# A change to a kernel

A Trainium2 kernel in raw Bass. Each change is traced through the code before it is run; then its result is given, and at the end why.

## The inputs

From the reference program:

~~~python
kernel_name = 'mk_adj_seq_d4_adj_r2_502f45'
~~~

The reference program's inputs, by name, type and shape:

~~~text
x: float32 [32, 256, 256]
adj: float32 [32, 256, 256]
L0_gnn_Wq: float32 [256, 256]
L0_gnn_bq: float32 [256]
L0_gnn_Wk: float32 [256, 256]
L0_gnn_bk: float32 [256]
L0_gnn_Wv: float32 [256, 256]
L0_gnn_bv: float32 [256]
L0_gnn_Wo: float32 [256, 256]
L0_gnn_bo: float32 [256]
L0_gnn_gamma: float32 [256]
L0_gnn_beta: float32 [256]
L1_gnn_W_q: float32 [256, 256]
L1_gnn_b_q: float32 [256]
L1_gnn_W_k: float32 [256, 256]
L1_gnn_b_k: float32 [256]
L1_gnn_W_v: float32 [256, 256]
L1_gnn_b_v: float32 [256]
L1_gnn_w_g: float32 [512]
L1_gnn_b_g: float32 []
L2_gnn_W_fc: float32 [256, 256]
L2_gnn_b_fc: float32 [256]
L2_gnn_w_q: float32 [256, 1]
L2_gnn_b_q: float32 [1]
L2_gnn_w_k: float32 [256, 1]
L2_gnn_b_k: float32 [1]
L3_gnn_Wq: float32 [256, 256]
L3_gnn_bq: float32 [256]
L3_gnn_Wk: float32 [256, 256]
L3_gnn_bk: float32 [256]
L3_gnn_Wv: float32 [256, 256]
L3_gnn_bv: float32 [256]
L3_gnn_Wo: float32 [256, 256]
L3_gnn_bo: float32 [256]
L3_gnn_gamma: float32 [256]
L3_gnn_beta: float32 [256]
~~~

## The kernel

This version passes the check below. Parts that the changes do not touch are left out, as marked.

~~~python
from contextlib import ExitStack
import concourse.bass as bass
from concourse import mybir
F32 = mybir.dt.float32
F32R = mybir.dt.float32r
BF16 = mybir.dt.bfloat16
ALU = mybir.AluOpType
ACT = mybir.ActivationFunctionType
AX_X = mybir.AxisListType.X
P = 128
LAYERS = 4
MHA_LAYERS = (0, 1, 3)
LN_LAYERS = (0, 3)
WT_LAYERS = (1, 3)
GAT = 2
GROUP = 8
RING = 6
NQK = 4
NVF = 4
NFP = 5
NLG = 4
LN_EPS = 1e-5
LOG_EPS = 1e-9
ADJ_MIN = 1e-8
MASKED = -1e30
KEPT = 1e38
NEG_BIG = -1e9
SLOPE = 0.01
K_LO, K_HI, Q_HI, Q_LO = range(4)
WEIGHTS = ("q0", "k0", "v0", "q1", "k1", "v1", "fc", "q3", "k3", "v3")
WIDER = ("v1", "fc")
PE, ACTE, DVE, POOL, SP = "pe", "act", "dve", "pool", "sp"
MHA_PLAN0 = {
    "T": {PE: [-0.473], ACTE: [-0.446], DVE: [-0.471]},
    "Q": {PE: [0.225], ACTE: [0.226], DVE: [0.227]},
    "P": {PE: [1.069], ACTE: [1.165], DVE: [1.986]},
    "V": {PE: [2.402], ACTE: [2.931], DVE: [2.849]},
# ... lines 38 to 47 left out
    "PC": {POOL: [4.559]},
}
MHA_PLAN1 = {
    "T": {PE: [-0.473], ACTE: [-0.446], DVE: [-0.471]},
    "Q": {PE: [0.225], ACTE: [0.226], DVE: [0.227]},
    "P": {PE: [1.069], ACTE: [1.165], DVE: [1.986]},
    "V": {PE: [2.402], ACTE: [2.931], DVE: [2.849]},
# ... lines 55 to 91 left out
    "Y": {DVE: [23.009], ACTE: [24.118], POOL: [23.516]},
}
FIRST_PLAN = {
    "LX": {SP: [-6.376]},
    "LR": {SP: [-4.102]},
    "PR": {POOL: [-3.153]},
}
LAST_PLAN = {
    "OUT": {SP: [24]},
}
GAT_PLAN = {
# ... lines 103 to 113 left out
PITCH = {0: (4, 4), 1: (4, 4), 2: (4.5, 4.5), 3: (4, 4)}
GAT_START, LAST_START = 15, 23
class Item:
    def __init__(self, group, layer, slot):
        self.group, self.l, self.slot = group, layer, slot
        self.batch = group * GROUP + slot
        self.mha, self.ln = layer in MHA_LAYERS, layer in LN_LAYERS
    def place(self, k, start, ahead):
        self.k, self.start = k, start
        self.mi = sum(i.mha for i in ahead)
        self.li = sum(i.ln for i in ahead)
        self.gi = sum(i.l == GAT for i in ahead)
        self.i0 = sum(i.l == 0 for i in ahead)
        self.i1 = sum(i.l == 1 for i in ahead)
        self.wi = sum(i.l in WT_LAYERS for i in ahead)
        self.ar = sum(i.l in (0, GAT) for i in ahead)
def all_items(batches):
    keyed = []
    for group in range(batches // GROUP):
        for layer, at in enumerate((0, GROUP, GAT_START, LAST_START)):
            for slot in range(GROUP):
                keyed.append((group, at + slot, layer, Item(group, layer, slot)))
    items = [x[-1] for x in sorted(keyed, key=lambda x: x[:3])]
    start = 0.0
    for k, i in enumerate(items):
        i.place(k, start, items[:k])
        start += PITCH[i.l][i.slot % 2]
    return items
# ... lines 142 to 151 left out
            at.append((-0.05 if n < 3 else 1.55 + (n - 3), 0, n, engine, "I", items[0]))
    at.sort(key=lambda x: x[:5])
    return {engine: [(stage, i, c) for _, _, c, e, stage, i in at if e == engine] for engine in (PE, ACTE, DVE, POOL, SP)}
GX_STAGES = {"T": "x", "Q": "q", "P": "k", "V": "v", "M": "m", "K": "kb", "W": "pt", "C": "av"}
def gnn_stack(nc, x, adj, adj_t, w, out):
    B, N, D = x.shape
    H, DH = 8, D // 8
    T = N // P
    C = D // P
    G = P // DH
    SCALE = 1.0 / float(DH) ** 0.5
    CH = C * T
    assert N == 2 * P and D == 2 * P
    items = all_items(B)
    order = schedule(items)
    mha = [i for i in items if i.mha]
    gats = [i for i in items if i.l == GAT]
    items_l0 = [i for i in items if i.l == 0]
    items_l1 = [i for i in items if i.l == 1]
    at = {(i.group, i.l, i.slot): i for i in items}
    gx_use, gx_list, sc_use, sc_list, ring_use, ring_list = {}, [], {}, [], {}, []
    pe_place = {(stage, i.k, c): n for n, (stage, i, c) in enumerate(order[PE])}
    def plan_gx(what, i):
        gx_use[what, i.k] = len(gx_list)
        gx_list.append((what, i))
    for stage, i, c in order[PE]:
        if stage == "V" and i.l == 1:
            plan_gx("va", i)
            plan_gx("vb", i)
        elif stage in GX_STAGES:
            plan_gx(GX_STAGES[stage], i)
            if stage == "P" and i.l == 1:
                plan_gx("ca", i)
        elif stage == "F":
            plan_gx("f", i)
        elif stage == "G":
            plan_gx(f"fp{c}", i)
        if stage in ("S", "E"):
            sc_use[stage, i.k, c] = len(sc_list)
            sc_list.append((stage, i, c))
        if stage == "E":
            for t in range(T):
                ring_use[i.k, T * c + t] = len(ring_list)
                ring_list.append((i, T * c + t))
    def in_order(one, other):
        assert pe_place[one] < pe_place[other], (one, other)
    for i in items:
        if i.k >= 2:
            j = items[i.k - 2]
            in_order(("V", j.k, 0) if j.mha else ("G", j.k, T - 1), ("T", i.k, 0))
    for n, i in enumerate(mha):
        if n >= NQK:
            in_order(("E", mha[n - NQK].k, C - 1), ("Q", i.k, 0))
        if n >= NVF:
# ... lines 206 to 211 left out
        j, d = ring_list[n]
        in_order(("A", j.k, d), ("E", i.k, c // T))
    for n, i in enumerate(items_l1[2:]):
        in_order(("S", items_l1[n].k, C - 1), ("P", i.k, 0))
    for n, i in enumerate(gats):
        if n >= NFP:
            in_order(("C", gats[n - NFP].k, 0), ("G", i.k, 0))
# ... lines 219 to 226 left out
    with ExitStack() as ctx:
        def sb(name, shape, dt=F32):
            return ctx.enter_context(nc.sbuf_tensor(name, shape, dt))
        def sem(name):
            return ctx.enter_context(nc.semaphore(name))
        def sbs(name, n, shape, dt=F32):
            return [sb(f"{name}{j}", shape, dt) for j in range(n)]
        def sems(name, n):
            return [sem(f"{name}{j}") for j in range(n)]
        gx = [ctx.enter_context(nc.psum_tensor(f"gx{j}", [P, 512], F32)) for j in range(2)]
        od = [ctx.enter_context(nc.psum_tensor(f"od{j}", [P, 512], F32)) for j in range(C)]
        sc = ctx.enter_context(nc.psum_tensor("sc", [P, G, T * N], F32))
        w_hi = {n: sb(f"wh_{n}", [P, C, D + 2 * (n in WIDER)], F32R) for n in WEIGHTS}
        w_lo = {n: sb(f"wl_{n}", [P, C, D + 2 * (n in WIDER)], F32R) for n in WEIGHTS}
        w_o = {l: sb(f"wo{l}", [P, C, D]) for l in LN_LAYERS}
        cr_hi, cr_lo = sb("cr_hi", [P, C, P], F32R), sb("cr_lo", [P, C, P], F32R)
        b_col = {n: sb(f"bc_{n}", [P, C]) for n in ("q0", "k0", "q1", "k1", "q3", "k3")}
        ln_row = {n: sb(f"lr_{n}", [P, D]) for n in ("g0", "g3", "e0", "e3")}
        fc_row = sb("fc_row", [P, D + 2])
        b_qk2 = sb("b_qk2", [P, 2])
        bg_row = sb("bg_row", [P, 2])
        eps_col = sb("eps_col", [P, 1])
        log_eps_col = sb("log_eps_col", [P, 1])
        row_sel = sb("row_sel", [P, 1])
        b_out = {l: sb(f"bo{l}", [P, D]) for l in MHA_LAYERS}
        ident_r = sb("ident_r", [P, P], F32R)
        ident = ident_r[:].bitcast(F32)
        ident_b = sb("ident_b", [P, P], BF16)
        ones_r = sb("ones_r", [P, P], F32R)
        ones = ones_r[:].bitcast(F32)
        pick = sb("pick", [P, C, P], F32R)
        xs = sb("xs", [P, GROUP, T, D])
        xt_hi = sbs("xt_hi", 2, [P, C, N], F32R)
        xt_lo = sbs("xt_lo", 2, [P, C, N], F32R)
        qk = sbs("qk", NQK, [P, 4, C, N], F32R)
        vf = sbs("vf", NVF, [P, T, D + 2])
# ... lines 263 to 266 left out
        negm = sbs("negm", 2, [P, C, T, G])
        negp = sbs("negp", 2, [P, T, P], F32R)
        m_rows = sbs("m_rows", 2, [P, N], F32R)
        c_rows = sbs("c_rows", 2, [P, N], F32R)
        gate_a = sbs("gate_a", 2, [P, T])
        rden = sbs("rden", C, [P, N])
        rden8 = sbs("rden8", C, [P, N // DH])
# ... lines 274 to 296 left out
        w_plain, w_first = sem("w_plain"), sem("w_first")
        w_hi_set, w_lo_set = sem("w_hi_set"), sem("w_lo_set")
        consts_set, cols_set, pick_set = sem("consts_set"), sem("cols_set"), sem("pick_set")
        rows_set, fc_set, cw_set = sem("rows_set"), sem("fc_set"), sem("cw_set")
        rep_set, folded, b_out_set, xb_set = sem("rep_set"), sem("folded"), sem("b_out_set"), sem("xb_set")
        gx_full = sems("gx_full", 2)
        s_full, e_full, av_done = sem("s_full"), sem("e_full"), sem("av_done")
        x_loaded, stored = sems("x_loaded", GROUP), sems("stored", GROUP)
        adjr_loaded, adjc_loaded = sems("adjr_loaded", 3), sems("adjc_loaded", 3)
        xt_hi_set, xt_lo_set = sem("xt_hi_set"), sem("xt_lo_set")
        qk_hi_set, qk_lo_set = sem("qk_hi_set"), sem("qk_lo_set")
        c_hi_set, c_lo_set, gate_set = sem("c_hi_set"), sem("c_lo_set"), sem("gate_set")
        v_set, set_aside, maxed, shifted, negp_set = sem("v_set"), sem("set_aside"), sem("maxed"), sem("shifted"), sem("negp_set")
        neg_hi_set, m_set, ident_set = sem("neg_hi_set"), sem("m_set"), sem("ident_set")
        exped, weighted = sem("exped"), sem("weighted")
# ... lines 312 to 319 left out
        def gx_of(what, i):
            return gx[gx_use[what, i.k] % 2]
        def gx_sem(what, i):
            return gx_full[gx_use[what, i.k] % 2]
        def gx_count(what, i):
            return gx_use[what, i.k] // 2 + 1
        def v_count(i):
            return i.mi + i.i1 + 1 + (i.l == 1)
        def gx_emptied(what, i):
            old, j = gx_list[gx_use[what, i.k] - 2]
            return {"x": (xt_lo_set, j.k + 1), "q": (qk_lo_set, 4 * j.mi + 2), "k": (qk_lo_set, 4 * j.mi + 4),
                    "ca": (c_lo_set, j.i1 + 1), "v": (v_set, v_count(j)), "va": (v_set, v_count(j) - 1), "vb": (v_set, v_count(j)), "m": (m_set, j.mi + 1),
                    "f": (f_set, j.mi + 1), "fp0": (fp_set, 2 * j.gi + 1), "fp1": (fp_set, 2 * j.gi + 2),
                    "kb": (lg_set, j.gi + 1), "pt": (p2t_set, j.gi + 1), "av": (x_gat_set, j.gi + 1)}[old]
        def sc_emptied(stage, i, c):
            old, j, d = sc_list[sc_use[stage, i.k, c] - 1]
            if old == "S":
                return (maxed, CH * j.mi + T * d + 1), (set_aside, C * j.mi + d + 1)
            return (exped, CH * j.mi + T * d + T),
        def x_ready(i):
            if i.l == 0:
                return x_loaded[i.slot], 16 * (i.group + 1)
            j = at[i.group, i.l - 1, i.slot]
            return (x_ln_set, j.li + 1) if j.ln else (f_set, j.mi + 1) if j.mha else (x_gat_set, j.gi + 1)
        def ring_slot(i, c):
            return ring_use[i.k, c] % RING
        def terms(hi_a, lo_a, hi_b, lo_b):
            return ((hi_a, hi_b), (hi_a, lo_b), (lo_a, hi_b))
        x_all = x.rearrange("b (t p) d -> b p t d", p=P)
        adj_all = adj.rearrange("b (t p) j -> b p t j", p=P)
        adj_t_all = adj_t.rearrange("b (t p) i -> b p t i", p=P)
        out_all = out.rearrange("b (t p) d -> b p t d", p=P)
        first_plain = [(b_col["q0"][:], w["bq0"]), (b_col["k0"][:], w["bk0"])]
# ... lines 353 to 360 left out
        plain += [(b_qk2[:, j:j + 1], w[n].to_broadcast([P, 1])) for j, n in enumerate(("bq2", "bk2"))]
        plain += [(bg_row[:], w["bg"].rearrange("k o -> o k").to_broadcast([P, 2]))]
        FC_STEPS = 2 * (C + 1) + 1
        CONSTS = 8
        ROW_STEPS = 11
        PICK_STEPS = 1 + 3 * G
        CW_STEPS = 2 * C
        block = ctx.enter_context(nc.Block())
        @block.sync
        def _(sp):
            def load_weight(n):
                name = WEIGHTS[n]
                sp.dma_start(staged[name][:, :, 0:D], w[name].rearrange("(c p) e -> p c e", p=P))\
                    .then_inc(w_raw[n], 16)
                if name == "v1":
                    sp.dma_start(staged[name][:, :, D:D + 2], w["g1"].rearrange("p (c k) -> p c k", c=C)).then_inc(w_raw[n], 16)
            rows_of = [a for a in items if a.l in (0, GAT)]
            for s, i, c in order[SP]:
                if s == "LX":
                    if i.k == GROUP - 1:
                        sp.wait_ge(w_lo_set, len(WEIGHTS))
                    if i.group:
                        sp.wait_ge(stored[i.slot], 16 * i.group)
                    sp.dma_start(xs[:, i.slot], x_all[i.batch]).then_inc(x_loaded[i.slot], 16)
                    if i.k == 0:
                        for dst, src in first_plain:
                            sp.dma_start(dst, src).then_inc(w_first, 16)
                        for n in range(3):
                            load_weight(n)
                elif s == "LR":
                    if i.ar >= 3:
                        j = rows_of[i.ar - 3]
                        if j.l == 0:
                            sp.wait_ge(mask_r_set, j.i0 + 1)
                        else:
                            sp.wait_ge(lg_set, j.gi + 1)
                    sp.dma_start(adj_r[i.ar % 3][:], adj_all[i.batch]).then_inc(adjr_loaded[i.ar % 3], 16)
                    if i.k == 0:
                        for dst, src in plain:
                            sp.dma_start(dst, src).then_inc(w_plain, 16)
                        for n in range(3, len(WEIGHTS)):
                            load_weight(n)
                elif s == "LC":
                    if i.mi >= 3:
                        j = mha[i.mi - 3]
                        if j.l == 0:
                            sp.wait_ge(masked_p, CH * j.i0 + CH)
                        else:
                            sp.wait_ge(weighted, CH * j.wi + CH)
                    sp.dma_start(adj_c[i.mi % 3][:], adj_t_all[i.batch]).then_inc(adjc_loaded[i.mi % 3], 16)
                elif s == "OUT":
                    sp.wait_ge(x_ln_set, i.li + 1)
                    sp.dma_start(out_all[i.batch], xs[:, i.slot]).then_inc(stored[i.slot], 16)
            for slot in range(GROUP):
                sp.wait_ge(stored[slot], 16 * (B // GROUP))
        @block.gpsimd
        def _(pool):
            pool.memset(eye0, 0.0).then_inc(consts_set, 1)
            pool.memset(ones, 1.0).then_inc(consts_set, 1)
            pool.memset(eps_col[:], LN_EPS).then_inc(consts_set, 1)
            pool.memset(log_eps_col[:], LOG_EPS).then_inc(consts_set, 1)
            pool.wait_ge(consts_set, 4)
            pool.affine_select(out=eye0, in_=eye0, compare_op=ALU.not_equal, fill=1.0, base=0,
                               pattern=[[-1, P]], channel_multiplier=1).then_inc(consts_set, 1)
            pool.wait_ge(consts_set, 5)
            pool.tensor_copy(ident_b[:], eye0).then_inc(consts_set, 1)
            for n in range(2):
                pool.memset(negp[n][:].bitcast(F32), 0.0).then_inc(consts_set, 1)
            pool.memset(cr_hi[:].bitcast(F32), 0.0).then_inc(rows_set, 1)
            pool.memset(cr_lo[:].bitcast(F32), 0.0).then_inc(rows_set, 1)
            pool.memset(row_sel[:], 0.0).then_inc(rows_set, 1)
            for g in range(G):
                pool.wait_ge(rows_set, 3 + g)
                pool.memset(row_sel[DH * g:DH * g + 2], -1.0).then_inc(rows_set, 1)
            pool.wait_ge(rows_set, 3 + G)
            for g in range(G):
                if g:
                    pool.wait_ge(rows_set, 3 + G + g)
                pool.memset(row_sel[DH * g:DH * g + 1], 0.0).then_inc(rows_set, 1)
            pool.wait_ge(rows_set, ROW_STEPS)
            flat_pick = pick[:].bitcast(F32)
            pool.memset(flat_pick, 0.0).then_inc(pick_set, 1)
            n = 1
            for rows, h, value in ((2, 0, 1.0), (4, 1, 1.0), (2, 1, 0.0)):
                for g in range(G):
                    pool.wait_ge(pick_set, n)
                    pool.memset(flat_pick[DH * g:DH * g + rows, h, :], value).then_inc(pick_set, 1)
                    n += 1
            pool.wait_ge(pick_set, PICK_STEPS)
# ... lines 450 to 454 left out
            def diagonal(buf):
                return buf[:].rearrange("p t (s n) -> p (t s) n", s=T)[:, 0:2 * T:T + 1, :]
            pool.wait_ge(ident_set, 1)
            eye = ident.unsqueeze(1).to_broadcast([P, T, P])
            for s, i, c in order[POOL]:
                if s == "PR":
# ... lines 461 to 469 left out
                    else:
                        pool.tensor_scalar(buf[:], buf[:], 1.0, -NEG_BIG, ALU.subtract, ALU.mult).then_inc(nb_set, 1)
                elif s == "XB":
                    if i.k == 0:
                        pool.wait_ge(b_out_set, 1)
                        pool.wait_ge(w_plain, 16 * len(plain))
                    pool.wait_ge(xt_lo_set, i.k + 1)
                    pool.tensor_tensor(xs[:, i.slot], xs[:, i.slot], b_out[i.l][:].unsqueeze(1).to_broadcast([P, T, D]), ALU.add)\
                        .then_inc(xb_set, 1)
                elif s == "PC":
                    buf = adj_c[i.mi % 3]
                    pool.wait_ge(adjc_loaded[i.mi % 3], 16 * (i.mi // 3 + 1))
                    if i.l == 0:
                        pool.tensor_tensor(diagonal(buf), diagonal(buf), eye, ALU.add).then_inc(eyed_c, 1)
                        pool.wait_ge(eyed_c, i.i0 + 1)
                        pool.tensor_scalar(buf[:], buf[:], 0.0, KEPT, ALU.is_gt, ALU.mult).then_inc(wt_set, 1)
                    elif i.l == 1:
# ... lines 487 to 505 left out
        def _(pe):
            def project(dst, stat, mov, first=True):
                for c in range(C):
                    for n, (st, mv_) in enumerate(terms(stat[0], stat[1], mov[0], mov[1])):
                        mm = pe.matmul(dst, st(c), mv_(c), start=(first and c == 0 and n == 0), stop=(c == C - 1 and n == 2))
                return mm
            def fold_biases():
                pe.wait_ge(w_plain, 16 * len(plain))
                pe.wait_ge(rep_set, C)
                for n, l in enumerate(LN_LAYERS):
                    dst = od[0][:, n * D:(n + 1) * D]
                    pe.matmul(dst, ones[0:1, :], bo_row[l], start=True, stop=False)
                    for h in range(C):
                        mm = pe.matmul(dst, bv_rep[l][:, h, :], w_o[l][:, h, :], start=False, stop=(h == C - 1))
                mm.then_inc(folded, 1)
            pe.wait_ge(consts_set, CONSTS)
            pe.wait_ge(ident_set, 1)
            for s, i, c in order[PE]:
# ... lines 524 to 534 left out
                elif s in "QP":
# ... lines 536 to 541 left out
                    if gx_use[what, i.k] >= 2:
                        pe.wait_ge(*gx_emptied(what, i))
                    wh, wl = w_hi[name], w_lo[name]
                    for m in range(C):
                        mm = project(gx_of(what, i)[:, m * N:(m + 1) * N],
                                     [lambda h, m=m: wh[:, h, m * P:(m + 1) * P],
                                      lambda h, m=m: wl[:, h, m * P:(m + 1) * P]],
                                     [lambda h: xh[:, h, :], lambda h: xl[:, h, :]])
                    mm.then_inc(gx_sem(what, i), 1)
                    if s == "P" and i.l == 1:
                        if newcomer:
                            pe.wait_ge(cw_set, CW_STEPS)
                        pe.wait_ge(*gx_emptied("ca", i))
                        project(gx_of("ca", i)[:, 0:N], [lambda h: cr_hi[:, h, :], lambda h: cr_lo[:, h, :]],
                                [lambda h: xh[:, h, :], lambda h: xl[:, h, :]]).then_inc(gx_sem("ca", i), 1)
                elif s == "V":
                    name = f"v{i.l}"
                    if newcomer:
                        pe.wait_ge(w_lo_set, WEIGHTS.index(name) + 1)
                    wh, wl = w_hi[name], w_lo[name]
                    if i.l != 1:
                        pe.wait_ge(*gx_emptied("v", i))
                    for t in range(T):
                        what = "v" if i.l != 1 else "vb" if t else "va"
# ... lines 566 to 576 left out
                elif s in "SE":
                    if i.k == 0 and s == "S" and c == 0:
                        fold_biases()
                    if c == 0:
                        if s == "S":
                            pe.wait_ge(qk_lo_set, 4 * i.mi + 4)
                            if i.l == 0:
                                pe.wait_ge(mask_r_set, i.i0 + 1)
                            if i.l == 1:
                                pe.wait_ge(c_lo_set, i.i1 + 1)
                        else:
                            pe.wait_ge(m_set, i.mi + 1)
                    if sc_use[s, i.k, c]:
                        for emptied in sc_emptied(s, i, c):
# ... lines 591 to 605 left out
                    for t in range(T):
# ... lines 607 to 612 left out
                        if extra is not None:
                            for g in range(G):
                                rows = slice(DH * g, DH * g + depth)
                                mm = pe.matmul(sc[:, g, t * N:(t + 1) * N], spread[rows, :], extra[rows, :],
                                               start=False, stop=True, skip_group_check=masked)
                    mm.then_inc(s_full if s == "S" else e_full, 1)
                elif s == "M":
                    pe.wait_ge(negp_set, i.mi + 1)
                    pe.wait_ge(*gx_emptied("m", i))
                    for n in range(T):
                        mm = pe.matmul(gx_of("m", i)[:, n * P:(n + 1) * P], negp[i.mi % 2][:, n, :], ident_r[:],
                                       start=True, stop=True)
                    mm.then_inc(gx_sem("m", i), 1)
                elif s == "A":
                    t, grp = c % T, c // T
# ... lines 628 to 674 left out
                    mm.then_inc(gx_sem("kb", i), 1)
# ... lines 676 to 683 left out
                    mm.then_inc(gx_sem("pt", i), 1)
# ... lines 685 to 693 left out
                    mm.then_inc(gx_sem("av", i), 1)
        @block.scalar
        def _(act):
            def split(n):
                name = WEIGHTS[n]
                act.wait_ge(w_raw[n], 32 if name == "v1" else 16)
                if name == "fc":
                    act.wait_ge(fc_set, FC_STEPS)
                act.activation(w_hi[name][:], staged[name][:, :, 0:D + 2 * (name in WIDER)], ACT.Copy,
                               scale=SCALE if name[0] == "q" else 1.0).then_inc(w_hi_set, 1)
            split(0)
            for s, i, c in order[ACTE]:
                newcomer = i.group == 0 and i.slot == 0
                if s == "I":
                    split(c)
                elif s == "T":
                    act.wait_ge(gx_sem("x", i), gx_count("x", i))
                    act.activation(xt_hi[i.k % 2][:].rearrange("p c n -> p (c n)"), gx_of("x", i)[:], ACT.Copy)\
                        .then_inc(xt_hi_set, 1)
                elif s in "QP" and i.mha:
                    what, slot = ("q", Q_HI) if s == "Q" else ("k", K_HI)
                    if newcomer:
                        act.wait_ge(cols_set, 1 if i.l == 0 else 3)
                        act.wait_ge(w_first, 32)
                    act.wait_ge(gx_sem(what, i), gx_count(what, i))
                    for h in range(C):
                        act.activation(qk[i.mi % NQK][:, slot, h, :], gx_of(what, i)[:, h * N:(h + 1) * N], ACT.Identity,
                                       bias=b_col[f"{what}{i.l}"][:, h:h + 1]).then_inc(qk_hi_set, 1)
                    if s == "P" and i.l == 1:
                        act.wait_ge(gx_sem("ca", i), gx_count("ca", i))
                        act.activation(c_rows[i.i1 % 2][:], gx_of("ca", i)[:, 0:N], ACT.Copy).then_inc(c_hi_set, 1)
                elif s == "V" and i.l == 1:
                    for t, what in enumerate(("va", "vb")):
                        act.wait_ge(gx_sem(what, i), gx_count(what, i))
                        act.activation(vf[i.mi % NVF][:, t, :], gx_of(what, i)[:, 0:D + 2], ACT.Copy).then_inc(v_set, 1)
                elif s == "V":
                    act.wait_ge(gx_sem("v", i), gx_count("v", i))
                    act.activation(vf[i.mi % NVF][:, :, 0:D], gx_of("v", i)[:].rearrange("p (t d) -> p t d", t=T), ACT.Copy)\
                        .then_inc(v_set, 1)
                elif s == "S":
                    act.wait_ge(s_full, C * i.mi + c + 1)
                    if i.mi or c:
                        act.wait_ge(maxed, CH * i.mi + T * c)
                    act.activation(aside[:], sc[:, 0:2, :], ACT.Copy).then_inc(set_aside, 1)
                elif s == "M":
                    act.wait_ge(gx_sem("m", i), gx_count("m", i))
                    act.activation(m_rows[i.mi % 2][:], gx_of("m", i)[:, 0:N], ACT.Copy)\
                        .then_inc(m_set, 1)
                elif s == "E":
                    if i.k == 0 and c == 0:
                        act.wait_ge(b_out_set, 1)
                        act.wait_ge(w_lo_set, len(WEIGHTS))
                    act.wait_ge(e_full, C * i.mi + c + 1)
                    for t in range(T):
# ... lines 748 to 775 left out
                    act.wait_ge(gx_sem("pt", i), gx_count("pt", i))
                    act.activation(buf[:, 512:1024], gx_of("pt", i)[:], ACT.Copy).then_inc(p2t_set, 1)
        @block.vector
        def _(dve):
            def split(n):
                name = WEIGHTS[n]
                dve.wait_ge(w_hi_set, n + 1)
                dve.scalar_tensor_tensor(out=w_lo[name][:], in0=staged[name][:, :, 0:D + 2 * (name in WIDER)],
                                         scalar=SCALE if name[0] == "q" else 1.0, in1=w_hi[name][:].bitcast(F32),
                                         op0=ALU.mult, op1=ALU.subtract).then_inc(w_lo_set, 1)
            def extend_fc():
                dve.wait_ge(w_raw[WEIGHTS.index("fc")], 16)
                ext = staged["fc"]
                n = 0
                for j in range(2):
                    for h in range(C):
                        dve.tensor_tensor_reduce(junk, ext[:, h, 0:D], w_qk2[:, j, :], 1.0, 0.0, ALU.mult, ALU.add,
                                                 ext[:, h, D + j:D + j + 1]).then_inc(fc_set, 1)
                        n += 1
                        dve.wait_ge(fc_set, n)
                    dve.tensor_tensor_reduce(junk, fc_row[:, 0:D], w_qk2[:, j, :], 1.0, 0.0, ALU.mult, ALU.add,
                                             fc_row[:, D + j:D + j + 1]).then_inc(fc_set, 1)
                    n += 1
                    dve.wait_ge(fc_set, n)
                dve.tensor_tensor(fc_row[:, D:D + 2], fc_row[:, D:D + 2], b_qk2[:], ALU.add).then_inc(fc_set, 1)
            def spread_rows():
                for dst, src in ((cr_hi, w_hi["v1"]), (cr_lo, w_lo["v1"])):
                    for h in range(C):
                        dve.tensor_copy(dst[:, h, :].rearrange("p (g r) -> p g r", g=G)[:, :, 0:2],
                                        src[:, h, D + 1:D + 2].bitcast(F32).unsqueeze(1).to_broadcast([P, G, 2])).then_inc(cw_set, 1)
            split(0)
            dve.wait_ge(consts_set, CONSTS)
            dve.wait_ge(rows_set, ROW_STEPS)
            dve.tensor_copy(ident_r[:], eye0).then_inc(ident_set, 1)
            for s, i, c in order[DVE]:
                if s == "I":
                    if c == 3:
                        dve.wait_ge(w_plain, 16 * len(plain))
                        for l in LN_LAYERS:
                            dve.tensor_copy(bv_rep[l], bv_col[l].unsqueeze(2).to_broadcast([P, C, P])).then_inc(rep_set, 1)
                    if c == WEIGHTS.index("fc"):
                        extend_fc()
                    split(c)
                    if c == WEIGHTS.index("v1"):
                        dve.wait_ge(w_lo_set, c + 1)
                        spread_rows()
                elif s == "T":
                    dve.wait_ge(xt_hi_set, i.k + 1)
                    dve.tensor_tensor(xt_lo[i.k % 2][:].rearrange("p c n -> p (c n)"), gx_of("x", i)[:],
                                      xt_hi[i.k % 2][:].bitcast(F32).rearrange("p c n -> p (c n)"), ALU.subtract)\
                        .then_inc(xt_lo_set, 1)
                elif s in "QP" and i.mha:
                    what, hi, lo = ("q", Q_HI, Q_LO) if s == "Q" else ("k", K_HI, K_LO)
                    for h in range(C):
                        if h == 0:
                            dve.wait_ge(qk_hi_set, 4 * i.mi + (2 if s == "Q" else 4))
                        dve.scalar_tensor_tensor(out=qk[i.mi % NQK][:, lo, h, :], in0=gx_of(what, i)[:, h * N:(h + 1) * N],
                                                 scalar=b_col[f"{what}{i.l}"][:, h:h + 1],
                                                 in1=qk[i.mi % NQK][:, hi, h, :].bitcast(F32),
                                                 op0=ALU.add, op1=ALU.subtract).then_inc(qk_lo_set, 1)
                    if s == "P" and i.l == 1:
                        dve.wait_ge(c_hi_set, i.i1 + 1)
                        rows = c_rows[i.i1 % 2]
                        dve.scalar_tensor_tensor(out=rows[:], in0=rows[:].bitcast(F32), scalar=row_sel[:],
                                                 in1=gx_of("ca", i)[:, 0:N], op0=ALU.mult, op1=ALU.add).then_inc(c_lo_set, 1)
                elif s == "S":
                    if i.k == 0 and c == 0:
                        dve.wait_ge(folded, 1)
# ... lines 844 to 848 left out
                    dve.tensor_reduce(neg[:, 2:4], sc[:, 2:4, :].rearrange("p g (t n) -> p g t n", t=T), AX_X, ALU.max,
                                      negate=True).then_inc(maxed, 1)
                    dve.wait_ge(set_aside, C * i.mi + c + 1)
                    dve.tensor_reduce(neg[:, 0:2], aside[:].rearrange("p g (t n) -> p g t n", t=T), AX_X, ALU.max,
                                      negate=True).then_inc(maxed, 1)
                elif s == "U":
                    neg = negm[i.mi % 2]
                    pad = negp[i.mi % 2][:].rearrange("p t (g c r) -> p c t g r", g=G, r=2)[:, 0:C]
                    dve.wait_ge(maxed, CH * i.mi + CH)
                    if i.l == 1:
                        a = gate_a[i.i1 % 2]
                        dve.wait_ge(v_set, v_count(i))
                        dve.tensor_scalar(a[:], vf[i.mi % NVF][:, :, D], bg_row[:, 0:1], None, ALU.add).then_inc(gate_set, 1)
                        dve.wait_ge(gate_set, i.i1 + 1)
                        for t in range(T):
                            dve.tensor_scalar(neg[:, :, t, :], neg[:, :, t, :], a[:, t:t + 1], a[:, t:t + 1], ALU.subtract, ALU.add)\
# ... lines 865 to 916 left out
                    dve.wait_ge(gx_sem("kb", i), gx_count("kb", i))
                    for t in range(T):
                        sums = dve.scalar_tensor_tensor(out=buf[:, t * N:(t + 1) * N], in0=gx_of("kb", i)[:, 0:N],
                                                      scalar=fp[i.gi % NFP][:, t, D:D + 1], in1=nb[:, t, :],
                                                      op0=ALU.add, op1=ALU.add)
# ... lines 922 to 934 left out
                    dve.wait_ge(gx_sem("av", i), gx_count("av", i))
                    for t in range(T):
                        xg = dve.scalar_tensor_tensor(out=xs[:, i.slot, t, :], in0=gx_of("av", i)[:, t * D:(t + 1) * D],
                                                      scalar=r2[i.gi % 2][:, t:t + 1], in1=xs[:, i.slot, t, :],
                                                      op0=ALU.mult, op1=ALU.add)
                    xg.then_inc(x_gat_set, 1)
def kernel(**inputs):
# ... lines 942 to 944 left out
    f = {k: np.asarray(v) for k, v in inputs.items()}
    def col(v):
        return np.ascontiguousarray(v.reshape(-1, P).T)
    arrays = {"x": f["x"], "adj": f["adj"], "adj_t": np.ascontiguousarray(f["adj"].transpose(0, 2, 1))}
    for l, prefix in ((0, "L0_gnn_W"), (3, "L3_gnn_W")):
        for m in "qkvo":
            arrays[f"w_{m}{l}"] = np.ascontiguousarray(f[prefix + m].T)
# ... lines 952 to 969 left out
    ap = {k: nc.dram_tensor(f"in_{k}", v.shape, mybir.dt.from_np(v.dtype), kind="ExternalInput").ap()
          for k, v in arrays.items()}
    out = nc.dram_tensor("out", f["x"].shape, F32, kind="ExternalOutput").ap()
    gnn_stack(nc, ap["x"], ap["adj"], ap["adj_t"], {k[2:]: v for k, v in ap.items() if k[:2] == "w_"}, out)
    r = run_bass_kernel_spmd(nc, [{f"in_{k}": v for k, v in arrays.items()}], core_ids=[0])
    return r.results[0]["out"]
~~~

## The check

Each version is built for the chip and then run in the instruction-level simulator with its race detector on. The run must end, and the outputs must be finite and agree with the reference within bounds. A version can fail by a data race, a semaphore race, a deadlock, NaN or inf, wrong values, a read of memory that it has not written, or a refusal by the build. The simulator fills memory that was never written with NaN and refuses most reads of bytes that still belong to an earlier tile. The race detector takes semaphore waits and drains, with what follows from them, as order. Queue order serves between TensorE's matmuls and transposes, except in the row-tile case below; on another engine it does not order a compute instruction's write after an earlier compute instruction's read, whatever the distance. It also counts as data races, when nothing orders them, two engines on one PSUM bank and 32-partition quadrant, reads included; two matmuls from different row tiles of one tiling mode into one bank and quadrant; and two Pool instructions in which different Q7 cores both read or both write the same 16 partitions, the cores being counted from each operand's start partition. A wait on an engine's compute instruction covers its earlier compute instructions. Most reads of SBUF or PSUM bytes last written under another tensor's name are refused, padding included.

## Change 1, to the kernel above

~~~diff
--- before.py
+++ after.py
@@ -31,7 +31,7 @@
 WIDER = ("v1", "fc")
 PE, ACTE, DVE, POOL, SP = "pe", "act", "dve", "pool", "sp"
 MHA_PLAN0 = {
-    "T": {PE: [-0.473], ACTE: [-0.446], DVE: [-0.471]},
+    "T": {ACTE: [-0.446], DVE: [-0.471]},
     "Q": {PE: [0.225], ACTE: [0.226], DVE: [0.227]},
     "P": {PE: [1.069], ACTE: [1.165], DVE: [1.986]},
     "V": {PE: [2.402], ACTE: [2.931], DVE: [2.849]},
@@ -48,6 +48,7 @@
     "PC": {POOL: [4.559]},
 }
 MHA_PLAN1 = {
+    "O": {PE: [3.6], ACTE: [3.61], DVE: [3.2]},
     "T": {PE: [-0.473], ACTE: [-0.446], DVE: [-0.471]},
     "Q": {PE: [0.225], ACTE: [0.226], DVE: [0.227]},
     "P": {PE: [1.069], ACTE: [1.165], DVE: [1.986]},
@@ -152,8 +153,8 @@
             at.append((-0.05 if n < 3 else 1.55 + (n - 3), 0, n, engine, "I", items[0]))
     at.sort(key=lambda x: x[:5])
     return {engine: [(stage, i, c) for _, _, c, e, stage, i in at if e == engine] for engine in (PE, ACTE, DVE, POOL, SP)}
-GX_STAGES = {"T": "x", "Q": "q", "P": "k", "V": "v", "M": "m", "K": "kb", "W": "pt", "C": "av"}
-def gnn_stack(nc, x, adj, adj_t, w, out):
+GX_STAGES = {"O": "ca", "T": "x", "Q": "q", "P": "k", "V": "v", "M": "m", "K": "kb", "W": "pt", "C": "av"}
+def gnn_stack(nc, x, x_t, adj, adj_t, w, out):
     B, N, D = x.shape
     H, DH = 8, D // 8
     T = N // P
@@ -180,8 +181,6 @@
             plan_gx("vb", i)
         elif stage in GX_STAGES:
             plan_gx(GX_STAGES[stage], i)
-            if stage == "P" and i.l == 1:
-                plan_gx("ca", i)
         elif stage == "F":
             plan_gx("f", i)
         elif stage == "G":
@@ -196,9 +195,12 @@
     def in_order(one, other):
         assert pe_place[one] < pe_place[other], (one, other)
     for i in items:
-        if i.k >= 2:
+        if i.k >= 2 and i.l:
             j = items[i.k - 2]
             in_order(("V", j.k, 0) if j.mha else ("G", j.k, T - 1), ("T", i.k, 0))
+        if i.mha:
+            in_order(("Q", i.k, 0), ("V", i.k, 0))
+            in_order(("P", i.k, 0), ("V", i.k, 0))
     for n, i in enumerate(mha):
         if n >= NQK:
             in_order(("E", mha[n - NQK].k, C - 1), ("Q", i.k, 0))
@@ -212,7 +214,7 @@
         j, d = ring_list[n]
         in_order(("A", j.k, d), ("E", i.k, c // T))
     for n, i in enumerate(items_l1[2:]):
-        in_order(("S", items_l1[n].k, C - 1), ("P", i.k, 0))
+        in_order(("S", items_l1[n].k, C - 1), ("O", i.k, 0))
     for n, i in enumerate(gats):
         if n >= NFP:
             in_order(("C", gats[n - NFP].k, 0), ("G", i.k, 0))
@@ -239,7 +241,6 @@
         w_hi = {n: sb(f"wh_{n}", [P, C, D + 2 * (n in WIDER)], F32R) for n in WEIGHTS}
         w_lo = {n: sb(f"wl_{n}", [P, C, D + 2 * (n in WIDER)], F32R) for n in WEIGHTS}
         w_o = {l: sb(f"wo{l}", [P, C, D]) for l in LN_LAYERS}
-        cr_hi, cr_lo = sb("cr_hi", [P, C, P], F32R), sb("cr_lo", [P, C, P], F32R)
         b_col = {n: sb(f"bc_{n}", [P, C]) for n in ("q0", "k0", "q1", "k1", "q3", "k3")}
         ln_row = {n: sb(f"lr_{n}", [P, D]) for n in ("g0", "g3", "e0", "e3")}
         fc_row = sb("fc_row", [P, D + 2])
@@ -247,7 +248,6 @@
         bg_row = sb("bg_row", [P, 2])
         eps_col = sb("eps_col", [P, 1])
         log_eps_col = sb("log_eps_col", [P, 1])
-        row_sel = sb("row_sel", [P, 1])
         b_out = {l: sb(f"bo{l}", [P, D]) for l in MHA_LAYERS}
         ident_r = sb("ident_r", [P, P], F32R)
         ident = ident_r[:].bitcast(F32)
@@ -256,6 +256,7 @@
         ones = ones_r[:].bitcast(F32)
         pick = sb("pick", [P, C, P], F32R)
         xs = sb("xs", [P, GROUP, T, D])
+        x_raw = sbs("x_raw", 2, [P, C, N])
         xt_hi = sbs("xt_hi", 2, [P, C, N], F32R)
         xt_lo = sbs("xt_lo", 2, [P, C, N], F32R)
         qk = sbs("qk", NQK, [P, 4, C, N], F32R)
@@ -267,6 +268,7 @@
         negm = sbs("negm", 2, [P, C, T, G])
         negp = sbs("negp", 2, [P, T, P], F32R)
         m_rows = sbs("m_rows", 2, [P, N], F32R)
+        c_pad = sbs("c_pad", 2, [P, T, P], F32R)
         c_rows = sbs("c_rows", 2, [P, N], F32R)
         gate_a = sbs("gate_a", 2, [P, T])
         rden = sbs("rden", C, [P, N])
@@ -297,15 +299,15 @@
         w_plain, w_first = sem("w_plain"), sem("w_first")
         w_hi_set, w_lo_set = sem("w_hi_set"), sem("w_lo_set")
         consts_set, cols_set, pick_set = sem("consts_set"), sem("cols_set"), sem("pick_set")
-        rows_set, fc_set, cw_set = sem("rows_set"), sem("fc_set"), sem("cw_set")
+        fc_set = sem("fc_set")
         rep_set, folded, b_out_set, xb_set = sem("rep_set"), sem("folded"), sem("b_out_set"), sem("xb_set")
         gx_full = sems("gx_full", 2)
         s_full, e_full, av_done = sem("s_full"), sem("e_full"), sem("av_done")
-        x_loaded, stored = sems("x_loaded", GROUP), sems("stored", GROUP)
+        x_loaded, stored, xt_loaded = sems("x_loaded", GROUP), sems("stored", GROUP), sems("xt_loaded", 2)
         adjr_loaded, adjc_loaded = sems("adjr_loaded", 3), sems("adjc_loaded", 3)
         xt_hi_set, xt_lo_set = sem("xt_hi_set"), sem("xt_lo_set")
         qk_hi_set, qk_lo_set = sem("qk_hi_set"), sem("qk_lo_set")
-        c_hi_set, c_lo_set, gate_set = sem("c_hi_set"), sem("c_lo_set"), sem("gate_set")
+        c_hi_set, c_pad_set, c_set, gate_set = sem("c_hi_set"), sem("c_pad_set"), sem("c_set"), sem("gate_set")
         v_set, set_aside, maxed, shifted, negp_set = sem("v_set"), sem("set_aside"), sem("maxed"), sem("shifted"), sem("negp_set")
         neg_hi_set, m_set, ident_set = sem("neg_hi_set"), sem("m_set"), sem("ident_set")
         exped, weighted = sem("exped"), sem("weighted")
@@ -328,7 +330,7 @@
         def gx_emptied(what, i):
             old, j = gx_list[gx_use[what, i.k] - 2]
             return {"x": (xt_lo_set, j.k + 1), "q": (qk_lo_set, 4 * j.mi + 2), "k": (qk_lo_set, 4 * j.mi + 4),
-                    "ca": (c_lo_set, j.i1 + 1), "v": (v_set, v_count(j)), "va": (v_set, v_count(j) - 1), "vb": (v_set, v_count(j)), "m": (m_set, j.mi + 1),
+                    "ca": (c_set, j.i1 + 1), "v": (v_set, v_count(j)), "va": (v_set, v_count(j) - 1), "vb": (v_set, v_count(j)), "m": (m_set, j.mi + 1),
                     "f": (f_set, j.mi + 1), "fp0": (fp_set, 2 * j.gi + 1), "fp1": (fp_set, 2 * j.gi + 2),
                     "kb": (lg_set, j.gi + 1), "pt": (p2t_set, j.gi + 1), "av": (x_gat_set, j.gi + 1)}[old]
         def sc_emptied(stage, i, c):
@@ -346,6 +348,7 @@
         def terms(hi_a, lo_a, hi_b, lo_b):
             return ((hi_a, hi_b), (hi_a, lo_b), (lo_a, hi_b))
         x_all = x.rearrange("b (t p) d -> b p t d", p=P)
+        x_t_all = x_t.rearrange("b (c p) n -> b p c n", p=P)
         adj_all = adj.rearrange("b (t p) j -> b p t j", p=P)
         adj_t_all = adj_t.rearrange("b (t p) i -> b p t i", p=P)
         out_all = out.rearrange("b (t p) d -> b p t d", p=P)
@@ -361,10 +364,8 @@
         plain += [(b_qk2[:, j:j + 1], w[n].to_broadcast([P, 1])) for j, n in enumerate(("bq2", "bk2"))]
         plain += [(bg_row[:], w["bg"].rearrange("k o -> o k").to_broadcast([P, 2]))]
         FC_STEPS = 2 * (C + 1) + 1
-        CONSTS = 8
-        ROW_STEPS = 11
+        CONSTS = 10
         PICK_STEPS = 1 + 3 * G
-        CW_STEPS = 2 * C
         block = ctx.enter_context(nc.Block())
         @block.sync
         def _(sp):
@@ -376,7 +377,12 @@
                     sp.dma_start(staged[name][:, :, D:D + 2], w["g1"].rearrange("p (c k) -> p c k", c=C)).then_inc(w_raw[n], 16)
             rows_of = [a for a in items if a.l in (0, GAT)]
             for s, i, c in order[SP]:
-                if s == "LX":
+                if s == "LT":
+                    if i.i0 >= 2:
+                        sp.wait_ge(xt_lo_set, items_l0[i.i0 - 2].k + 1)
+                    for j in items_l0[0:2] if i.i0 == 0 else items_l0[i.i0:i.i0 + (i.i0 > 1)]:
+                        sp.dma_start(x_raw[j.i0 % 2][:], x_t_all[j.batch]).then_inc(xt_loaded[j.i0 % 2], 16)
+                elif s == "LX":
                     if i.k == GROUP - 1:
                         sp.wait_ge(w_lo_set, len(WEIGHTS))
                     if i.group:
@@ -426,18 +432,7 @@
             pool.tensor_copy(ident_b[:], eye0).then_inc(consts_set, 1)
             for n in range(2):
                 pool.memset(negp[n][:].bitcast(F32), 0.0).then_inc(consts_set, 1)
-            pool.memset(cr_hi[:].bitcast(F32), 0.0).then_inc(rows_set, 1)
-            pool.memset(cr_lo[:].bitcast(F32), 0.0).then_inc(rows_set, 1)
-            pool.memset(row_sel[:], 0.0).then_inc(rows_set, 1)
-            for g in range(G):
-                pool.wait_ge(rows_set, 3 + g)
-                pool.memset(row_sel[DH * g:DH * g + 2], -1.0).then_inc(rows_set, 1)
-            pool.wait_ge(rows_set, 3 + G)
-            for g in range(G):
-                if g:
-                    pool.wait_ge(rows_set, 3 + G + g)
-                pool.memset(row_sel[DH * g:DH * g + 1], 0.0).then_inc(rows_set, 1)
-            pool.wait_ge(rows_set, ROW_STEPS)
+                pool.memset(c_pad[n][:].bitcast(F32), 0.0).then_inc(consts_set, 1)
             flat_pick = pick[:].bitcast(F32)
             pool.memset(flat_pick, 0.0).then_inc(pick_set, 1)
             n = 1
@@ -473,7 +468,10 @@
                     if i.k == 0:
                         pool.wait_ge(b_out_set, 1)
                         pool.wait_ge(w_plain, 16 * len(plain))
-                    pool.wait_ge(xt_lo_set, i.k + 1)
+                    if i.l == 0:
+                        pool.wait_ge(*x_ready(i))
+                    else:
+                        pool.wait_ge(xt_lo_set, i.k + 1)
                     pool.tensor_tensor(xs[:, i.slot], xs[:, i.slot], b_out[i.l][:].unsqueeze(1).to_broadcast([P, T, D]), ALU.add)\
                         .then_inc(xb_set, 1)
                 elif s == "PC":
@@ -548,12 +546,6 @@
                                       lambda h, m=m: wl[:, h, m * P:(m + 1) * P]],
                                      [lambda h: xh[:, h, :], lambda h: xl[:, h, :]])
                     mm.then_inc(gx_sem(what, i), 1)
-                    if s == "P" and i.l == 1:
-                        if newcomer:
-                            pe.wait_ge(cw_set, CW_STEPS)
-                        pe.wait_ge(*gx_emptied("ca", i))
-                        project(gx_of("ca", i)[:, 0:N], [lambda h: cr_hi[:, h, :], lambda h: cr_lo[:, h, :]],
-                                [lambda h: xh[:, h, :], lambda h: xl[:, h, :]]).then_inc(gx_sem("ca", i), 1)
                 elif s == "V":
                     name = f"v{i.l}"
                     if newcomer:
@@ -583,7 +575,7 @@
                             if i.l == 0:
                                 pe.wait_ge(mask_r_set, i.i0 + 1)
                             if i.l == 1:
-                                pe.wait_ge(c_lo_set, i.i1 + 1)
+                                pe.wait_ge(c_set, i.i1 + 1)
                         else:
                             pe.wait_ge(m_set, i.mi + 1)
                     if sc_use[s, i.k, c]:
@@ -616,6 +608,12 @@
                                 mm = pe.matmul(sc[:, g, t * N:(t + 1) * N], spread[rows, :], extra[rows, :],
                                                start=False, stop=True, skip_group_check=masked)
                     mm.then_inc(s_full if s == "S" else e_full, 1)
+                elif s == "O":
+                    pe.wait_ge(c_pad_set, i.i1 + 1)
+                    pe.wait_ge(*gx_emptied("ca", i))
+                    for n in range(T):
+                        mm = pe.matmul(gx_of("ca", i)[:, n * P:(n + 1) * P], c_pad[i.i1 % 2][:, n, :], ident_r[:], start=True, stop=True)
+                    mm.then_inc(gx_sem("ca", i), 1)
                 elif s == "M":
                     pe.wait_ge(negp_set, i.mi + 1)
                     pe.wait_ge(*gx_emptied("m", i))
@@ -707,9 +705,17 @@
                 if s == "I":
                     split(c)
                 elif s == "T":
-                    act.wait_ge(gx_sem("x", i), gx_count("x", i))
-                    act.activation(xt_hi[i.k % 2][:].rearrange("p c n -> p (c n)"), gx_of("x", i)[:], ACT.Copy)\
-                        .then_inc(xt_hi_set, 1)
+                    hi = xt_hi[i.k % 2][:].rearrange("p c n -> p (c n)")
+                    if i.l == 0:
+                        act.wait_ge(xt_loaded[i.i0 % 2], 16 * (i.i0 // 2 + 1))
+                        if i.k >= 2:
+                            j = items[i.k - 2]
+                            what = "fp1" if j.l == GAT else "vb" if j.l == 1 else "v"
+                            act.wait_ge(gx_sem(what, j), gx_count(what, j))
+                        act.activation(hi, x_raw[i.i0 % 2][:].rearrange("p c n -> p (c n)"), ACT.Copy).then_inc(xt_hi_set, 1)
+                    else:
+                        act.wait_ge(gx_sem("x", i), gx_count("x", i))
+                        act.activation(hi, gx_of("x", i)[:], ACT.Copy).then_inc(xt_hi_set, 1)
                 elif s in "QP" and i.mha:
                     what, slot = ("q", Q_HI) if s == "Q" else ("k", K_HI)
                     if newcomer:
@@ -719,9 +725,6 @@
                     for h in range(C):
                         act.activation(qk[i.mi % NQK][:, slot, h, :], gx_of(what, i)[:, h * N:(h + 1) * N], ACT.Identity,
                                        bias=b_col[f"{what}{i.l}"][:, h:h + 1]).then_inc(qk_hi_set, 1)
-                    if s == "P" and i.l == 1:
-                        act.wait_ge(gx_sem("ca", i), gx_count("ca", i))
-                        act.activation(c_rows[i.i1 % 2][:], gx_of("ca", i)[:, 0:N], ACT.Copy).then_inc(c_hi_set, 1)
                 elif s == "V" and i.l == 1:
                     for t, what in enumerate(("va", "vb")):
                         act.wait_ge(gx_sem(what, i), gx_count(what, i))
@@ -735,6 +738,9 @@
                     if i.mi or c:
                         act.wait_ge(maxed, CH * i.mi + T * c)
                     act.activation(aside[:], sc[:, 0:2, :], ACT.Copy).then_inc(set_aside, 1)
+                elif s == "O":
+                    act.wait_ge(gx_sem("ca", i), gx_count("ca", i))
+                    act.activation(c_rows[i.i1 % 2][:], gx_of("ca", i)[:, 0:N], ACT.Copy).then_inc(c_set, 1)
                 elif s == "M":
                     act.wait_ge(gx_sem("m", i), gx_count("m", i))
                     act.activation(m_rows[i.mi % 2][:], gx_of("m", i)[:, 0:N], ACT.Copy)\
@@ -798,14 +804,8 @@
                     n += 1
                     dve.wait_ge(fc_set, n)
                 dve.tensor_tensor(fc_row[:, D:D + 2], fc_row[:, D:D + 2], b_qk2[:], ALU.add).then_inc(fc_set, 1)
-            def spread_rows():
-                for dst, src in ((cr_hi, w_hi["v1"]), (cr_lo, w_lo["v1"])):
-                    for h in range(C):
-                        dve.tensor_copy(dst[:, h, :].rearrange("p (g r) -> p g r", g=G)[:, :, 0:2],
-                                        src[:, h, D + 1:D + 2].bitcast(F32).unsqueeze(1).to_broadcast([P, G, 2])).then_inc(cw_set, 1)
             split(0)
             dve.wait_ge(consts_set, CONSTS)
-            dve.wait_ge(rows_set, ROW_STEPS)
             dve.tensor_copy(ident_r[:], eye0).then_inc(ident_set, 1)
             for s, i, c in order[DVE]:
                 if s == "I":
@@ -816,12 +816,10 @@
                     if c == WEIGHTS.index("fc"):
                         extend_fc()
                     split(c)
-                    if c == WEIGHTS.index("v1"):
-                        dve.wait_ge(w_lo_set, c + 1)
-                        spread_rows()
                 elif s == "T":
                     dve.wait_ge(xt_hi_set, i.k + 1)
-                    dve.tensor_tensor(xt_lo[i.k % 2][:].rearrange("p c n -> p (c n)"), gx_of("x", i)[:],
+                    turned_x = x_raw[i.i0 % 2][:].rearrange("p c n -> p (c n)") if i.l == 0 else gx_of("x", i)[:]
+                    dve.tensor_tensor(xt_lo[i.k % 2][:].rearrange("p c n -> p (c n)"), turned_x,
                                       xt_hi[i.k % 2][:].bitcast(F32).rearrange("p c n -> p (c n)"), ALU.subtract)\
                         .then_inc(xt_lo_set, 1)
                 elif s in "QP" and i.mha:
@@ -833,11 +831,6 @@
                                                  scalar=b_col[f"{what}{i.l}"][:, h:h + 1],
                                                  in1=qk[i.mi % NQK][:, hi, h, :].bitcast(F32),
                                                  op0=ALU.add, op1=ALU.subtract).then_inc(qk_lo_set, 1)
-                    if s == "P" and i.l == 1:
-                        dve.wait_ge(c_hi_set, i.i1 + 1)
-                        rows = c_rows[i.i1 % 2]
-                        dve.scalar_tensor_tensor(out=rows[:], in0=rows[:].bitcast(F32), scalar=row_sel[:],
-                                                 in1=gx_of("ca", i)[:, 0:N], op0=ALU.mult, op1=ALU.add).then_inc(c_lo_set, 1)
                 elif s == "S":
                     if i.k == 0 and c == 0:
                         dve.wait_ge(folded, 1)
@@ -851,6 +844,15 @@
                     dve.wait_ge(set_aside, C * i.mi + c + 1)
                     dve.tensor_reduce(neg[:, 0:2], aside[:].rearrange("p g (t n) -> p g t n", t=T), AX_X, ALU.max,
                                       negate=True).then_inc(maxed, 1)
+                elif s == "O":
+                    gate_c = vf[i.mi % NVF][:, :, D + 1:D + 2].to_broadcast([P, T, G])
+                    pad = c_pad[i.i1 % 2][:].rearrange("p t (g r) -> p t g r", g=G)
+                    dve.wait_ge(v_set, v_count(i))
+                    if i.i1 >= 2:
+                        dve.wait_ge(c_set, i.i1 - 1)
+                    dve.tensor_copy(pad[:, :, :, 0], gate_c).then_inc(c_hi_set, 1)
+                    dve.wait_ge(c_hi_set, i.i1 + 1)
+                    dve.tensor_tensor(pad[:, :, :, 1], gate_c, pad[:, :, :, 0].bitcast(F32), ALU.subtract).then_inc(c_pad_set, 1)
                 elif s == "U":
                     neg = negm[i.mi % 2]
                     pad = negp[i.mi % 2][:].rearrange("p t (g c r) -> p c t g r", g=G, r=2)[:, 0:C]
@@ -945,7 +947,7 @@
     f = {k: np.asarray(v) for k, v in inputs.items()}
     def col(v):
         return np.ascontiguousarray(v.reshape(-1, P).T)
-    arrays = {"x": f["x"], "adj": f["adj"], "adj_t": np.ascontiguousarray(f["adj"].transpose(0, 2, 1))}
+    arrays = {"x": f["x"], "x_t": np.ascontiguousarray(f["x"].transpose(0, 2, 1)), "adj": f["adj"], "adj_t": np.ascontiguousarray(f["adj"].transpose(0, 2, 1))}
     for l, prefix in ((0, "L0_gnn_W"), (3, "L3_gnn_W")):
         for m in "qkvo":
             arrays[f"w_{m}{l}"] = np.ascontiguousarray(f[prefix + m].T)
@@ -970,6 +972,6 @@
     ap = {k: nc.dram_tensor(f"in_{k}", v.shape, mybir.dt.from_np(v.dtype), kind="ExternalInput").ap()
           for k, v in arrays.items()}
     out = nc.dram_tensor("out", f["x"].shape, F32, kind="ExternalOutput").ap()
-    gnn_stack(nc, ap["x"], ap["adj"], ap["adj_t"], {k[2:]: v for k, v in ap.items() if k[:2] == "w_"}, out)
+    gnn_stack(nc, ap["x"], ap["x_t"], ap["adj"], ap["adj_t"], {k[2:]: v for k, v in ap.items() if k[:2] == "w_"}, out)
     r = run_bass_kernel_spmd(nc, [{f"in_{k}": v for k, v in arrays.items()}], core_ids=[0])
     return r.results[0]["out"]
~~~

### Trace

1. The diff, in order:
 - `MHA_PLAN0` loses PE's "T"; `MHA_PLAN1` gains "O" on PE 3.6, ACT 3.61, DVE 3.2.
 - `GX_STAGES` maps "O" to "ca"; the "ca" planning inside "P" goes; `in_order` asserts change.
 - `cr_hi`, `cr_lo`, `row_sel` and semaphores `rows_set`, `cw_set`, `c_lo_set` go; `x_raw`, `c_pad`, `xt_loaded`, `c_pad_set`, `c_set` come.
 - `gx_emptied("ca")` names `c_set`; `CONSTS` goes from 8 to 10.
 - SP gains an "LT" branch; Pool gains two memsets and an "XB" wait for layer 0.
 - PE, ACT and DVE gain "O"; their old "ca" code goes; ACT and DVE "T" read `x_raw` for layer 0.
 - The host passes `x_t`.

2. Constants. Increments of `consts_set` are four memsets, `affine_select`, `tensor_copy`, then two per trip of the `negp`/`c_pad` loop: 4+1+1+4 = 10, which equals `CONSTS`. The removed `rows_set` and `cw_set` waits go together with their increments. `row_sel` and `cr_*` have no remaining printed reader.

3. Space. `x_raw` is 2 x 2 x 256 x 4 = 4096 bytes per partition and `c_pad` is 2 x 2 x 128 x 4 = 2048. The removed `cr_*` return 2048. Net growth is about 4 KiB; the total cannot be formed from the printed lines.

4. The gate path "O". DVE waits `v_set >= v_count(i)`, so both `va` and `vb` have been copied into `vf`. It writes column 32g of `c_pad` with the rounded value, waits `c_hi_set >= i1+1`, then writes column 32g+1 with the remainder. The wait covers the same-engine read after write. With G = 4 and r = 32, the view `p t (g r)` fills 128 columns. The other columns hold zeros from the Pool memsets, and DVE waited `consts_set >= 10` at the start. PE waits `c_pad_set` and transposes each 128-column block, so rows 32g and 32g+1 of `c_rows` become high part and remainder, as `row_sel` gave before.

5. Does `c_pad` get overwritten too early? For i1 = 0 and 1 there is no wait and the buffers are fresh. For i1 = 2, `c_set >= 1` means ACT has copied item 0's "ca", which followed PE's completed transposes out of `c_pad[0]`. That closes reuse, and for i1 = 5 the wait is 4, item 3's copy. For `c_rows`, the assert places "S" of item n before "O" of item n+2 on PE. PE's matmuls complete in program order as the Trainium skill states for TensorE, so the `gx_full` increment seen by ACT covers the earlier reads.

6. Reuse of `xt_hi`/`xt_lo` without PE's "T". For layer 0 and k >= 2, ACT waits on the full semaphore for "v", "vb" or "fp1" of items[k-2]. The new asserts put that item's Q and P before its V, so PE's reads of the old buffer are over. DVE's `xt_lo` write waits `xt_hi_set >= k+1`, which follows that ACT instruction. For "XB", layer 0 no longer transposes out of `xs`, so waiting on `x_loaded` supplies the needed write-before-read.

7. Who fills `x_raw`? The only write in the printed code is in SP:
 `if s == "LT":` ... `sp.dma_start(x_raw[j.i0 % 2][:], x_t_all[j.batch]).then_inc(xt_loaded[j.i0 % 2], 16)`.
 Its arithmetic is sound: i0 = 0 loads items 0 and 1, i0 = 1 loads the empty slice `items_l0[1:1]`, i0 = 2 waits for item 0's `xt_lo_set` and loads slot 0, taking `xt_loaded[0]` to 32, which is what ACT awaits as 16*(2//2+1).

8. Does the branch ever run? It runs only if `order[SP]` holds a stage "LT". `order` comes from `schedule`, which draws stages from the plan tables plus "I". `FIRST_PLAN` is printed in full and has "LX", "LR" and "PR"; `LAST_PLAN` has "OUT". The diff adds no "LT" line to any table.
 The hunk headers settle whether an addition is hidden: `-31,7 +31,7` carries no net line, `-48,6 +48,7` adds one line, and that line is "O". The next hunk is `-152,8 +153,8`, still offset by one. So nothing was inserted in `FIRST_PLAN`, `GAT_PLAN` or in `schedule` before line 152.
 Parts of the tables and of `schedule` are left out (lines 38 to 47, 55 to 91, 103 to 113, 142 to 151). The earlier program had no "LT" branch in SP and no buffer for it, so an unused "LT" entry there has no support in the printed lines.

9. The consequence, first trip. For item k = 0, layer 0, ACT still has "T" at -0.446, and executes `act.wait_ge(xt_loaded[0], 16)`. No other printed instruction increments `xt_loaded`, so its value stays 0 and ACT stops before the first `xt_hi_set`.
 DVE's "T" then waits `xt_hi_set >= 1`, and Pool's "XB" has its own later waits on `b_out_set`. ACT cannot produce later `w_hi_set` splits queued after "T". SP's "LX" for k = 7 waits `w_lo_set >= 10`, which needs those splits; SP stalls too. No queue has a way to release ACT.

10. Could a read of unwritten `x_raw` come first? ACT's read sits behind the wait, and DVE's sits behind `xt_hi_set`, so neither read is reached. The result would be a stall, not NaN.

11. Remaining: whether PE's "O" at 3.6 comes before layer 1's "S", which waits `c_set >= i1+1`, depends on plan lines left out. ACT's V at 2.931 and DVE's "O" at 3.2 precede it, which is consistent.

12. Weighing. The gate transpose, the buffer reuse and the constant counts close on printed waits. The new load of `x_raw` has a handler without a scheduled stage, and the first layer-0 "T" on ACT waits for its semaphore on every schedule. The forecast is a hang; the remaining doubt is an "LT" entry in unprinted plan lines.

Verdict before the run: it deadlocks (chance of passing: 12 in 100).

### Result

The version deadlocked.

~~~text
DeadlockException: Deadlock detected!
simulate(): machine quiescent with 55 timeline(s) still parked — deadlock:
  core 0 I-102: parked on SemWait { wait: SyncWait { sync_type: semaphore, id: 185, ant_name: Some("masked_p"), wait_mode: sem_ge_imm, wait_value: Some(4), wait_reg: None }, receive_overhead_ns: 0 }
  core 0 I-2089: parked on SemWait { wait: SyncWait { sync_type: semaphore, id: 152, ant_name: Some("xt_lo_set"), wait_mode: sem_ge_imm, wait_value: Some(1), wait_reg: None }, receive_overhead_ns: 29 }
~~~

## Why change 1 failed

Another version passed the same check. Against the failing version:

~~~diff
--- before.py
+++ after.py
@@ -93,6 +93,7 @@
     "Y": {DVE: [23.009], ACTE: [24.118], POOL: [23.516]},
 }
 FIRST_PLAN = {
+    "LT": {SP: [-6.6]},
     "LX": {SP: [-6.376]},
     "LR": {SP: [-4.102]},
     "PR": {POOL: [-3.153]},
~~~

Change 1 makes layer 0's "T" read `x_raw`, which only SP's new `s == "LT"` branch fills. `order[SP]` holds only stages drawn from the plan tables, and no "LT" entry was added to any. No DMA therefore increments `xt_loaded`.

For item 0, ACT waits `xt_loaded[0] >= 16` at value 0 for ever, so `xt_hi_set` stays 0. DVE's "T" waits for `xt_hi_set >= 1` and never increments `xt_lo_set`. The message shows two of the consequences. I-2089 is parked on `xt_lo_set >= 1`, likely PE's first projection, whose wait is in left-out lines. I-102 is parked on `masked_p >= 4`, likely SP's "LC" at mi = 3: CH*0 + CH with CH = C*T = 4. The message does not print ACT's own wait.

The repair adds `"LT": {SP: [-6.6]}` to `FIRST_PLAN`. SP then issues the loads: item 0's trip fetches items 0 and 1, and each later trip fetches one from i0 = 2 on. This cures the fault.

The deciding rule comes from the code: a handler runs only for a scheduled stage, and a wait needs an incrementer. A chip would hang as well, since the program has no increment; the Trainium skill lists unsatisfiable semaphore waits as a cause of hangs. No chip was run.

The trace in hindsight. The forecast was right, by the real cause. Step 8 decided it: `FIRST_PLAN` is printed in full without "LT", and the hunk offsets rule out an insertion into the tables. Step 9 followed it to ACT's wait.

One detail of step 9 likely names the wrong place of SP's stall: "SP's "LX" for k = 7 waits `w_lo_set >= 10` ... SP stalls too". SP likely parks earlier, at "LC" for mi = 3, on `masked_p >= 4`, which fits the message, though it names no engine. That "LX" does carry the quoted wait, and SP does stall.

Steps 8 and 11 leaned partly on left-out plan lines. The result settles step 8's doubt: no unprinted "LT" entry existed. The passing version shows in the simulator that step 11's order of "O" and "S" causes no deadlock. No second fault was named.

To carry over. When a change adds a handler for a new stage name in a table-driven kernel, check that a plan table schedules that stage on that engine. Otherwise the semaphore that only this handler increments is never raised.
